# A change to a kernel

A Trainium2 kernel in raw Bass. Each change is traced through the code before it is run; then its result is given, and at the end why.

## The inputs

From the reference program:

~~~python
kernel_name = 'mk_adj_preln_d4_adj_r2_848ea0'
~~~

The reference program's inputs, by name, type and shape:

~~~text
x: float32 [64, 128, 384]
adj: float32 [64, 128, 128]
L0_gnn_Wq: float32 [384, 384]
L0_gnn_bq: float32 [384]
L0_gnn_Wk: float32 [384, 384]
L0_gnn_bk: float32 [384]
L0_gnn_Wv: float32 [384, 384]
L0_gnn_bv: float32 [384]
L0_gnn_beta: float32 []
L1_gnn_W_left: float32 [384, 384]
L1_gnn_b_left: float32 [384]
L1_gnn_W_self: float32 [384, 384]
L1_gnn_b_self: float32 [384]
L1_gnn_W_right: float32 [384, 384]
L1_gnn_b_right: float32 [384]
L1_gnn_gamma: float32 [384]
L1_gnn_beta: float32 [384]
L2_gnn_Wl: float32 [2, 384, 384]
L2_gnn_bl: float32 [2, 384]
L2_gnn_Ws: float32 [2, 384, 384]
L2_gnn_bs: float32 [2, 384]
L2_gnn_Wr: float32 [2, 384, 384]
L2_gnn_br: float32 [2, 384]
L2_gnn_ln_w: float32 [2, 384]
L2_gnn_ln_b: float32 [2, 384]
L3_gnn_Wq: float32 [384, 384]
L3_gnn_Wk: float32 [384, 384]
L3_gnn_Wv: float32 [384, 384]
L3_gnn_bv: float32 [384]
L3_gnn_Wo: float32 [384, 384]
L3_gnn_bo: float32 [384]
~~~

## The kernel

This version passes the check below. Parts that the changes do not touch are left out, as marked.

~~~python
from contextlib import ExitStack
import numpy as np
import concourse.bass as bass
from concourse import mybir
F32 = mybir.dt.float32
F16 = mybir.dt.float16
I32 = mybir.dt.int32
ALU = mybir.AluOpType
ACT = mybir.ActivationFunctionType
AX = mybir.AxisListType
G = 64
P = 128
D = 384
C = D // P
H = 12
HD = D // H
HC = P // HD
VW = HD + 2
EPS_PRE = 1e-5
# ... lines 20 to 25 stand in the diff
    return slice(c * P, (c + 1) * P)
class Turn:
    def __init__(self, eng, phase, t, values=None):
        self.eng, self.phase, self.t, self.values = eng, phase, t, values
# ... lines 30 to 38 left out
    def done(self, k=0, each=1, base=None):
        base = self.phase.base if base is None else base
        return self._value(self._affine(self.t, each, each * (k + 1 + base)))
    def graph(self, k=0):
        return self._value(self.phase.graph_of(self._affine(self.t, 1, k)))
    def graph_done(self, k=0, base=0):
        return self._value(self._affine(self.phase.graph_of(self._affine(self.t, 1, k)), 1, 1 + base))
    def kind(self, k=0):
        return self.phase.kind_of(self._affine(self.t, 1, k))
    def has(self, k):
        return not isinstance(self.t, int) or 0 <= self.t + k < self.phase.tasks
    def slot(self, k=0):
        return (self.t + k) % 2 if isinstance(self.t, int) else (self.t[1] + k) % 2
class Phase:
    tasks = G
    def __init__(self, base=0, first=2, after=0):
        self.base, self.first, self.after = base, first, after
# ... lines 56 to 59 left out
    def run(self, eng, step):
# ... lines 61 to 66 left out
        for t in range(self.tasks - 2, self.tasks + self.after):
            step(Turn(eng, self, t))
class TwoLayerPhase(Phase):
    tasks = 2 * G
    def kind_of(self, t):
        if isinstance(t, int):
            return "first" if t == 0 or (t % 2 and t < self.tasks - 1) else "second"
        return "first" if t[1] % 2 else "second"
# ... lines 75 to 81 stand in the diff
            step(Turn(eng, self, t))
        with eng.Fori(2, G - 1) as i:
# ... lines 84 to 90 stand in the diff
        return
    eng.wait_ge(sem, value)
def three_products(pe, out, stat, move, first=True, last=True):
    pe.matmul(out, stat[0], move[0], start=first, stop=False)
    pe.matmul(out, stat[0], move[1], start=False, stop=False)
    return pe.matmul(out, stat[1], move[0], start=False, stop=last)
def build(nc, ins, out):
    with ExitStack() as ctx:
        def sb(stack, name, shape, dt=F32):
            return stack.enter_context(nc.sbuf_tensor(name, shape, dt))
# ... lines 101 to 108 left out
        raw_bias = sb(ctx, "raw_bias", [P, 10, D])
        ident = sb(ctx, "identity", [P, P])
        beside = sb(ctx, "right_of_left_of_diagonal", [P, 2, P])
        minus_half = sb(ctx, "minus_half", [P, 1])
        ones16 = sb(ctx, "ones16", [P, P], F16)
        adj_tile = sb(ctx, "adj_tile", [P, 2, P])
# ... lines 115 to 118 left out
        scale = sb(ctx, "weight_scale", [P, 4])
        unscale = sb(ctx, "weight_unscale", [P, 4])
# ... lines 121 to 124 left out
        def wait_apart(eng, *awaited):
            eng.wait_ge(tables_ready, 1)
            for semaphore, value in awaited:
                wait(eng, semaphore, value)
        def load_weights(sp, matrices, biases):
            for k, name in enumerate(matrices):
                src = name if not isinstance(name, str) else ins[name]
                sp.dma_start(raw[:, k], src.rearrange("(c p) n -> p c n", p=P)).then_inc(weights_loaded, 16)
            for k, name in enumerate(biases):
                src = name if not isinstance(name, str) else ins[name]
                if len(src.shape) == 0 or src.shape[-1] == 1:
                    sp.dma_start(raw_bias[:, k, 0:1], src.partition_broadcast(P)).then_inc(weights_loaded, 16)
# ... lines 137 to 143 stand in the diff
            n_prepared, n_turned, n_split = prepared["phases"], prepared["turned"], prepared["split"]
            prepared["phases"] += 1
            group_of = {k: g for g, (ms, _) in enumerate(groups) for k in ms}
            work = [(k, c) for k in sorted(group_of) for c in range(C)]
# ... lines 148 to 151 left out
            with nc.Block() as block:
                if load:
                    @block.sync
                    def _(sp):
                        load_weights(sp, *load)
                @block.gpsimd
                def _(pool):
                    if tables:
                        made = sem("tables_made")
                        pool.memset(ident[:, :], 0.0).then_inc(made, 1)
# ... lines 162 to 169 left out
                        pool.affine_select(out=beside[:, 1, :], in_=beside[:, 1, :], compare_op=ALU.is_gt, fill=0.0,
                                           base=0, pattern=[[1, P]], channel_multiplier=-1).then_inc(tables_ready, 1)
# ... lines 172 to 174 left out
                def _(dve):
                    def link(ins_):
                        prepared["chain"] += 1
                        ins_.then_inc(dve_chain, 1)
                        dve.wait_ge(dve_chain, prepared["chain"])
                    link(dve.memset(amax[:, :, :], 0.0))
                    dve.wait_ge(weights_loaded, weights_asked[0] if not load else 16 * (len(load[0]) + len(load[1])))
                    last = None
                    for g, (ms, bs) in enumerate(groups):
                        for n, k in enumerate(ms):
                            last = dve.tensor_reduce(amax[:, g, n:n + 1], raw[:, k], AX.XY, ALU.max,
                                                     apply_absolute_value=True)
                        for n, k in enumerate(bs):
                            last = dve.tensor_reduce(amax[:, g, len(ms) + n:len(ms) + n + 1], raw_bias[:, k], AX.X,
# ... lines 189 to 192 left out
                    link(dve.tensor_scalar(pow2[:, :].bitcast(I32), gall[:, :].bitcast(I32), EXPONENT, None,
                                           ALU.bitwise_and))
                    link(dve.tensor_scalar(pow2[:, :], pow2[:, :], 2.0 ** -60, None, ALU.max))
                    link(dve.reciprocal(scale[:, :], pow2[:, :]))
# ... lines 197 to 206 stand in the diff
                        g = group_of[k]
                        dve.scalar_tensor_tensor(out=w_lo[:, k, c], in0=src, scalar=scale[:, g:g + 1],
                                                 in1=w_hi[:, k, c], op0=ALU.mult, op1=ALU.subtract).then_inc(lo_ready, 1)
                    if extra:
                        extra(dve, link)
                @block.scalar
                def _(act):
                    act.wait_ge(scaled, n_prepared + 1)
                    for n, (k, c) in enumerate(work):
# ... lines 216 to 219 left out
                        act.activation(w_hi[:, k, c], src, ACT.Copy, scale=scale[:, g:g + 1]).then_inc(hi_ready, 1)
                if transposed:
                    @block.tensor
                    def _(pe):
# ... lines 224 to 231 left out
        def attention(tag, w_hi, w_lo, last_layer, next_load, bias_rows=None, v_bias=None, minus_beta=None, out_bias=None):
            with ExitStack() as s:
                h = sb(s, f"{tag}_h", [P, D])
                hT = [sb(s, f"{tag}_hT_{a}", [P, 2, D], F16) for a in ("hi", "lo")]
                qT = [sb(s, f"{tag}_qT_{a}", [P, D], F16) for a in ("hi", "lo")]
                kT = [sb(s, f"{tag}_kT_{a}", [P, D], F16) for a in ("hi", "lo")]
                v = [sb(s, f"{tag}_v_{a}", [P, 2, H, VW], F16) for a in ("hi", "lo")]
# ... lines 239 to 242 left out
                pT = [sb(s, f"{tag}_pT_{a}", [P, H, P], F16) for a in ("hi", "lo")]
# ... lines 244 to 254 left out
                    oT = [sb(s, f"{tag}_oT_{a}", [P, D], F16) for a in ("hi", "lo")]
# ... lines 256 to 295 left out
                with nc.Block() as block:
# ... lines 297 to 307 left out
                            sp.dma_start(adj_tile[:, n_.slot(k), :], ins["adj"][n_.graph(k)]).then_inc(adj_loaded, 16)
# ... lines 309 to 338 left out
                        def add_to_x(n_, k):
                            wait(pool, attended_ready, n_.done(k))
                            wait(pool, x_done, n_.done(k - 1))
                            pool.tensor_tensor(xsum[:, :], attended[:, :], v_bias[:, :], ALU.add).then_inc(xsum_ready, 1)
                            wait_apart(pool, (xsum_ready, n_.done(k)))
                            g = n_.graph(k)
                            pool.tensor_tensor(x[:, g, :], x[:, g, :], xsum[:, :], ALU.add).then_inc(x_done, 1)
# ... lines 346 to 377 left out
                        def turned_hi(n_, k):
                            wait(act, v_psum, n_.done(k - 2))
                            wait(act, hT_psum, n_.done(k))
                            act.activation(hT[0][:, n_.slot(k), :], hT_bank[:, 0:D], ACT.Copy).then_inc(hT_hi, 1)
# ... lines 382 to 441 left out
                        def stats(n_, k):
                            if not last_layer:
                                wait_apart(dve, (x_loaded, n_.done(k, 16)))
                            dve.bn_stats(bn[:, :], x[:, n_.graph(k), :]).then_inc(stats_done, 1)
                        def mean_var(n_, k):
                            wait_apart(dve, (stats_done, n_.done(k)))
                            dve.bn_aggr(mv[:, :], bn[:, :]).then_inc(mean_ready, 1)
                        def var_eps(n_, k):
                            wait(dve, ln_ready, n_.done(k - 1))
                            wait(dve, mean_ready, n_.done(k))
                            dve.tensor_scalar(ve[:, 0:1], mv[:, 1:2], EPS_PRE, None, ALU.add)
                            dve.tensor_scalar(ve[:, 1:2], mv[:, 0:1], -1.0, None, ALU.mult).then_inc(var_ready, 1)
# ... lines 454 to 466 left out
                        def turned_lo(n_, k):
                            wait(dve, hT_hi, n_.done(k))
                            dve.tensor_tensor(hT[1][:, n_.slot(k), :], hT_bank[:, 0:D], hT[0][:, n_.slot(k), :],
                                              ALU.subtract).then_inc(hT_lo, 1)
# ... lines 471 to 592 left out
                    def _(pe):
                        pe.wait_ge(tables_ready, 1)
                        pe.wait_ge(setup, setups)
                        def turn_h(n_, k):
                            wait(pe, hT_lo, n_.done(k - 1))
                            if last_layer:
                                wait(pe, result_ready, n_.done(k - 4, base=0))
                            wait(pe, h_ready, n_.done(k))
                            for c in range(C):
                                mm = pe.transpose(hT_bank[:, c128(c)], h[:, c128(c)], ident[:, :])
                            mm.then_inc(hT_psum, 1)
# ... lines 604 to 613 left out
                        def project_v(n_, k):
                            wait(pe, v_lo, n_.done(k - 1))
                            if last_layer:
                                wait(pe, oT_lo, n_.done(k - 2, base=0))
# ... lines 618 to 621 left out
                        def score(n_):
# ... lines 623 to 629 left out
                            mm.then_inc(s_psum, 1)
# ... lines 631 to 651 left out
                        def project_out(n_, k):
                            wait(pe, oT_lo, n_.done(k, base=0))
# ... lines 654 to 659 left out
                        def step(n_):
# ... lines 661 to 675 left out
                            if n_.has(0):
                                wait(pe, max_ready[C - 1], n_.done())
# ... lines 678 to 687 left out
                                wait(pe, attended_ready, n_.done(-2))
                                attend(n_, -1)
                        phase.run(pe, step)
# ... lines 691 to 711 stand in the diff
                sides = sb(s, f"{tag}_sides", [P, 2, P])
                sidesv = [sb(s, f"{tag}_sides_{a}", [P, 2, P], F16) for a in ("hi", "lo")]
                cx = sb(s, f"{tag}_ctx", [P, D])
                o = sb(s, f"{tag}_o", [P, D])
                og = sb(s, f"{tag}_og", [P, D])
                ob = sb(s, f"{tag}_ob", [P, D])
                bn = sb(s, f"{tag}_bn", [P, 6])
                mv = sb(s, f"{tag}_mean_var", [P, 2])
                ve = sb(s, f"{tag}_var_eps", [P, 2])
# ... lines 721 to 738 stand in the diff
                group = {"only": 0, "first": 0, "second": 1}
                def hTs(n_, k, c):
                    return hT[0][:, n_.slot(k), c128(c)], hT[1][:, n_.slot(k), c128(c)]
                with nc.Block() as block:
                    @block.sync
# ... lines 744 to 752 stand in the diff
                        pool.wait_ge(tables_ready, 1)
                        def norm(n_, k):
                            wait(pool, d["var_ready"], n_.graph_done(k, graph_base))
                            wait(pool, d["h_ready"], n_.graph_done(k, graph_base - 1))
                            pool.tensor_tensor(ln[:, 0:1], ve[:, 0:1], minus_half[:, :], ALU.pow).then_inc(d["rstd_ready"], 1)
                            wait(pool, d["rstd_ready"], n_.graph_done(k, graph_base))
# ... lines 759 to 780 stand in the diff
                                if n_.kind(k - 1) == "first":
# ... lines 782 to 808 stand in the diff
                        act.wait_ge(tables_ready, 1)
                        def normed(n_, k):
                            wait_apart(act, (d["ln_ready"], n_.graph_done(k, graph_base)), (d["hT_psum"], n_.done(k - 1)))
                            act.activation(h[:, :], x[:, n_.graph(k), :], ACT.Relu, bias=ln[:, 1:2],
                                           scale=ln[:, 0:1]).then_inc(d["h_ready"], 1)
                        def turned_hi(n_, k):
# ... lines 815 to 827 stand in the diff
                            act.activation(o[:, :], cx[:, :], ACT.Identity, bias=cln[:, 1:2],
                                           scale=cln[:, 0:1]).then_inc(d["o_ready"], 1)
                        def second_input(n_, k):
                            wait(act, d["tail_ready"], n_.done(k))
                            wait(act, d["hT_psum"], n_.done(k + 1))
                            act.activation(h2[:, :], ob[:, :], ACT.Relu).then_inc(d["h2_ready"], 1)
                        def step(n_):
                            if isinstance(n_.t, int) and n_.t == 0:
# ... lines 836 to 862 stand in the diff
                            dve.tensor_scalar(ve[:, 1:2], mv[:, 0:1], -1.0, None, ALU.mult).then_inc(d["var_ready"], 1)
                        def turned_lo(n_, k):
                            wait(dve, d["hT_hi"], n_.done(k))
                            dve.tensor_tensor(hT[1][:, n_.slot(k), :], hT_bank[:, 0:D], hT[0][:, n_.slot(k), :],
                                              ALU.subtract).then_inc(d["hT_lo"], 1)
                        def row_max(n_):
                            wait(dve, d["u_psum"], n_.done())
                            dve.tensor_reduce(nraw[:, :], u_bank[:, 0:P], AX.X, ALU.max, negate=True).then_inc(d["rmax_ready"], 1)
                            wait(dve, d["rmax_ready"], n_.done())
                            dve.tensor_scalar(nmax[:, :], nraw[:, :], scalev, None, ALU.mult).then_inc(d["nmax_ready"], 1)
                        def mask(n_):
                            wait(dve, d["adj_loaded"], n_.done(0, 16))
# ... lines 875 to 945 stand in the diff
                        def turn_h(n_, k):
                            if n_.kind(k) == "second":
                                wait(pe, d["h2_ready"], n_.graph_done(k))
                                src = h2
                            else:
                                wait(pe, d["h_ready"], n_.graph_done(k, graph_base))
# ... lines 952 to 955 left out
                        def similarity(n_):
                            wait(pe, d["hT_lo"], n_.done())
                            for c in range(C):
                                mm = three_products(pe, u_bank[:, 0:P], hTs(n_, 0, c), hTs(n_, 0, c),
                                                    first=c == 0, last=c == C - 1)
# ... lines 961 to 991 stand in the diff
              ["L1_gnn_b_left", "L1_gnn_b_self", "L1_gnn_b_right", "L1_gnn_gamma", "L1_gnn_beta"])
        L2 = ([ins[f"L2_gnn_W{w}"][n] for n in (0, 1) for w in "lsr"],
              [ins[f"L2_gnn_{b}"][n] for n in (0, 1) for b in ("bl", "bs", "br", "ln_w", "ln_b")])
        L3 = (["L3_gnn_Wq", "L3_gnn_Wk", "L3_gnn_Wv", "L3_gnn_Wo"], ["L3_gnn_bv", "L3_gnn_bo"])
# ... lines 996 to 1037 stand in the diff
            bvT = sb(s, "L3_bvT", [P, C, P])
            bvT16 = [sb(s, f"L3_bvT_{a}", [P, C, P], F16) for a in ("hi", "lo")]
            prepare("W3", w_hi, w_lo, [([0], []), ([1], []), ([2], []), ([3], [])], True)
            turned, split, summed = sem("bv_turned"), sem("bv_split"), sem("bv_summed")
            with nc.Block() as block:
                @block.tensor
                def _(pe):
# ... lines 1045 to 1053 left out
                def _(dve):
# ... lines 1055 to 1058 left out
                    dve.tensor_tensor(bvT16[1][:, :, :], turned_bv, bvT16[0][:, :, :], ALU.subtract).then_inc(split, 1)
# ... lines 1060 to 1082 left out
~~~

## The check

Each version is built for the chip and then run in the instruction-level simulator with its race detector on. The run must end, and the outputs must be finite and agree with the reference within bounds. A version can fail by a data race, a semaphore race, a deadlock, NaN or inf, wrong values, a read of memory that it has not written, or a refusal by the build. The simulator fills memory that was never written with NaN and refuses most reads of bytes that still belong to an earlier tile.

## Change 1, to the kernel above

~~~diff
--- before.py
+++ after.py
@@ -20,6 +20,7 @@
 EPS_LN = 1e-12
 MASKED = -9e15
 LOWEST = -3.4e38
+SMALLEST = 1e-37
 EXPONENT = 0x7F800000
 TOP = 8.0
 def c128(c):
@@ -75,7 +76,6 @@
     def graph_of(self, t):
         if isinstance(t, int):
             return t // 2 + t % 2 if self.kind_of(t) == "first" else (t - 1) // 2 if t % 2 else t // 2 - 1
-        assert t[0] == 2
         return (1, (t[1] + 1) // 2) if t[1] % 2 else (1, t[1] // 2 - 1)
     def run(self, eng, step):
         for t in (0, 1, 2):
@@ -84,7 +84,7 @@
             values = {"i": i}
             step(Turn(eng, self, (2, -1), values))
             step(Turn(eng, self, (2, 0), values))
-        for t in (self.tasks - 3, self.tasks - 2, self.tasks - 1):
+        for t in range(self.tasks - 3, self.tasks + self.after):
             step(Turn(eng, self, t))
 def wait(eng, sem, value):
     if isinstance(value, int) and value <= 0:
@@ -137,7 +137,15 @@
                 else:
                     sp.dma_start(raw_bias[:, k], src.partition_broadcast(P)).then_inc(weights_loaded, 16)
             weights_asked[0] += 16 * (len(matrices) + len(biases))
-        def prepare(tag, w_hi, w_lo, groups, transposed, scaled_biases=(), extra=None, load=None, tables=False):
+        def split_bias_rows(dve, link, rows, high, low, biases):
+            dve.memset(rows[:, :, :], 0.0)
+            for n, (k, g) in enumerate(biases):
+                link(dve.tensor_scalar(high[:, :], raw_bias[:, k], scale[:, g:g + 1], None, ALU.mult))
+                link(dve.scalar_tensor_tensor(out=low[:, :], in0=raw_bias[:, k], scalar=scale[:, g:g + 1],
+                                              in1=high[:, :], op0=ALU.mult, op1=ALU.subtract))
+                dve.tensor_copy(rows[0:1, n, :], high[0:1, :])
+                link(dve.tensor_copy(rows[32:33, n, :], low[32:33, :]))
+        def prepare(tag, w_hi, w_lo, groups, transposed, extra=None, load=None, tables=False):
             reduced, scaled, dve_chain = sem("w_amax"), sem("w_scaled"), sem("w_chain")
             all_max = sem("w_all_max")
             turned, hi_ready, lo_ready = sem("w_turned"), sem("w_hi"), sem("w_lo")
@@ -197,10 +205,6 @@
                     dve.tensor_scalar(scale[:, :], scale[:, :], TOP, None, ALU.mult)
                     dve.tensor_scalar(unscale[:, :], pow2[:, :], 1.0 / TOP, None, ALU.mult).then_inc(scaled, 1)
                     dve.wait_ge(scaled, n_prepared + 1)
-                    for k, g, dst in scaled_biases:
-                        last = dve.tensor_scalar(dst, raw_bias[:, k], scale[:, g:g + 1], None, ALU.mult)
-                    if scaled_biases:
-                        link(last)
                     for n, (k, c) in enumerate(work):
                         dve.wait_ge(hi_ready, n_split + n + 1)
                         src = banks[n % 6][:, 0:D] if transposed else raw[:, k, c]
@@ -691,21 +695,19 @@
         d = {}
         for name in ("adj_loaded", "stats_done", "mean_ready", "var_ready", "rstd_ready", "ln_ready", "h_ready", "h2_ready",
                      "hT_psum", "hT_hi", "hT_lo", "u_psum", "rmax_ready", "nmax_ready", "p_ready", "e_ready", "diag_ready",
-                     "den_ready", "recip_ready", "row_ready", "row2_ready",
-                     "l_psum", "l_sum", "l_hi", "l_lo", "r_psum", "r_sum", "r_hi", "r_lo", "s_psum", "s_sum",
+                     "den_ready", "scaled_den_ready", "eps_ready",
+                     "l_psum", "l_hi", "l_lo", "r_psum", "r_hi", "r_lo", "s_psum", "own_ready",
                      "eT_psum", "a_sum", "a_hi", "a_lo", "c_psum", "ctx_ready", "cstats_done", "cmean_ready", "cvar_ready",
-                     "crstd_ready", "cscale_ready", "cln_ready", "o_ready", "gained", "tail_ready", "x_done"):
+                     "crstd_ready", "cln_ready", "o_ready", "gained", "tail_ready", "x_done"):
             d[name] = None
-        def directed(tag, phase, graph_base, w_hi, w_lo, tables, next_load):
+        def directed(tag, phase, graph_base, w_hi, w_lo, bias_rows, tables, next_load):
             with ExitStack() as s:
                 h = sb(s, f"{tag}_h", [P, D])
                 h2 = sb(s, f"{tag}_h2", [P, D])
                 hT = [sb(s, f"{tag}_hT_{a}", [P, 2, D], F16) for a in ("hi", "lo")]
-                left = sb(s, f"{tag}_left", [P, D])
-                right = sb(s, f"{tag}_right", [P, D])
-                own = sb(s, f"{tag}_own", [P, D])
                 leftv = [sb(s, f"{tag}_left_{a}", [P, D], F16) for a in ("hi", "lo")]
                 rightv = [sb(s, f"{tag}_right_{a}", [P, D], F16) for a in ("hi", "lo")]
+                own = sb(s, f"{tag}_own_weighted", [P, D])
                 e = sb(s, f"{tag}_e", [P, P])
                 em = sb(s, f"{tag}_e_masked", [P, P])
                 junk = sb(s, f"{tag}_junk", [P, P])
@@ -721,18 +723,16 @@
                 ln = sb(s, f"{tag}_ln_scale_bias", [P, 2])
                 cbn = sb(s, f"{tag}_cbn", [P, 6])
                 cmv = sb(s, f"{tag}_cmean_var", [P, 2])
-                cve = sb(s, f"{tag}_cvar_eps", [P, 2, 2])
-                crstd = sb(s, f"{tag}_crstd", [P, 1])
+                cve = sb(s, f"{tag}_cvar_eps", [P, 2])
                 cln = sb(s, f"{tag}_cln_scale_bias", [P, 2])
                 nraw = sb(s, f"{tag}_nraw", [P, 1])
                 nmax = sb(s, f"{tag}_nmax", [P, 1])
                 zsum = sb(s, f"{tag}_zsum", [P, 1])
                 tsum = sb(s, f"{tag}_tsum", [P, 1])
-                diag = sb(s, f"{tag}_diag", [P, 2])
+                diag = sb(s, f"{tag}_diag", [P, 1])
                 den = sb(s, f"{tag}_den", [P, 1])
-                recip = sb(s, f"{tag}_recip", [P, 1])
-                row = sb(s, f"{tag}_row", [P, 2])
-                row2 = sb(s, f"{tag}_row2", [P, 1])
+                scaled_den = sb(s, f"{tag}_scaled_den", [P, 1])
+                eps = sb(s, f"{tag}_eps", [P, 1])
                 scalev = float(D) ** -0.5
                 hT_bank, u_bank, l_bank, r_bank, e_bank, s_bank, c_bank = banks[0:7]
                 W = {"only": 0, "first": 0, "second": 3}
@@ -744,9 +744,10 @@
                     def _(sp):
                         load_weights(sp, *next_load)
                         def step(n_):
-                            before, read = n_.done(-1, 16), n_.done(-2)
-                            wait_apart(sp, (d["adj_loaded"], before), (d["e_ready"], read))
-                            sp.dma_start(adj_tile[:, n_.slot(), :], ins["adj"][n_.graph()]).then_inc(d["adj_loaded"], 16)
+                            if n_.has(0):
+                                before, read = n_.done(-1, 16), n_.done(-2)
+                                wait_apart(sp, (d["adj_loaded"], before), (d["e_ready"], read))
+                                sp.dma_start(adj_tile[:, n_.slot(), :], ins["adj"][n_.graph()]).then_inc(d["adj_loaded"], 16)
                         phase.run(sp, step)
                     @block.gpsimd
                     def _(pool):
@@ -759,22 +760,18 @@
                             pool.tensor_tensor(ln[:, 1:2], ve[:, 1:2], ln[:, 0:1], ALU.mult).then_inc(d["ln_ready"], 1)
                         def ctx_norm(n_, k):
                             wait(pool, d["cvar_ready"], n_.done(k))
-                            wait(pool, d["cscale_ready"], n_.done(k - 1))
-                            pool.tensor_tensor(crstd[:, :], cve[:, n_.slot(k), 0:1], minus_half[:, :], ALU.pow)\
-                                .then_inc(d["crstd_ready"], 1)
+                            wait(pool, d["o_ready"], n_.done(k - 1))
+                            pool.tensor_tensor(cln[:, 0:1], cve[:, 0:1], minus_half[:, :], ALU.pow).then_inc(d["crstd_ready"], 1)
                             wait(pool, d["crstd_ready"], n_.done(k))
-                            wait(pool, d["o_ready"], n_.done(k - 1))
-                            pool.tensor_tensor(cln[:, 0:1], row[:, n_.slot(k):n_.slot(k) + 1], crstd[:, :], ALU.mult)\
-                                .then_inc(d["cscale_ready"], 1)
-                            wait(pool, d["cscale_ready"], n_.done(k))
-                            pool.tensor_tensor(cln[:, 1:2], cve[:, n_.slot(k), 1:2], cln[:, 0:1], ALU.mult).then_inc(d["cln_ready"], 1)
-                        def low(n_, hi_sem, lo_sem, full, pair):
-                            wait(pool, hi_sem, n_.done())
-                            pool.tensor_tensor(pair[1], full, pair[0], ALU.subtract).then_inc(lo_sem, 1)
+                            pool.tensor_tensor(cln[:, 1:2], cve[:, 1:2], cln[:, 0:1], ALU.mult).then_inc(d["cln_ready"], 1)
+                        def sides_lo(n_):
+                            wait(pool, d["a_hi"], n_.done())
+                            pool.tensor_tensor(sidesv[1][:, :, :], sides[:, :, :], sidesv[0][:, :, :],
+                                               ALU.subtract).then_inc(d["a_lo"], 1)
                         def gain(n_, k):
                             wait(pool, d["o_ready"], n_.done(k))
                             wait(pool, d["tail_ready"], n_.done(k - 1))
-                            pool.tensor_tensor(og[:, :], o[:, :], tables[n_.kind(k)][3], ALU.mult).then_inc(d["gained"], 1)
+                            pool.tensor_tensor(og[:, :], o[:, :], tables[n_.kind(k)][0], ALU.mult).then_inc(d["gained"], 1)
                         def offset(n_, k):
                             wait(pool, d["gained"], n_.done(k))
                             if n_.has(k - 1):
@@ -782,27 +779,21 @@
                                     wait(pool, d["h2_ready"], n_.graph_done(k - 1))
                                 else:
                                     wait(pool, d["x_done"], n_.graph_done(k - 1, graph_base))
-                            pool.tensor_tensor(ob[:, :], og[:, :], tables[n_.kind(k)][4], ALU.add).then_inc(d["tail_ready"], 1)
+                            pool.tensor_tensor(ob[:, :], og[:, :], tables[n_.kind(k)][1], ALU.add).then_inc(d["tail_ready"], 1)
                         def step(n_):
                             if isinstance(n_.t, int) and n_.t == 0:
                                 norm(n_, 0)
                                 norm(n_, 1)
                             if n_.has(-1):
                                 ctx_norm(n_, -1)
-                            low(n_, d["l_hi"], d["l_lo"], left[:, :], (leftv[0][:, :], leftv[1][:, :]))
+                            if n_.has(0):
+                                sides_lo(n_)
                             if n_.has(-1):
                                 gain(n_, -1)
-                            low(n_, d["a_hi"], d["a_lo"], sides[:, :, :], (sidesv[0][:, :, :], sidesv[1][:, :, :]))
-                            if n_.has(-1):
                                 offset(n_, -1)
-                            low(n_, d["r_hi"], d["r_lo"], right[:, :], (rightv[0][:, :], rightv[1][:, :]))
                             if n_.has(2) and n_.kind(2) != "second":
                                 norm(n_, 2)
                         phase.run(pool, step)
-                        end = Turn(pool, phase, phase.tasks)
-                        ctx_norm(end, -1)
-                        gain(end, -1)
-                        offset(end, -1)
                     @block.scalar
                     def _(act):
                         act.preload_act_table(ACT.Exp)
@@ -815,13 +806,22 @@
                             wait(act, d["hT_psum"], n_.done(k))
                             act.activation(hT[0][:, n_.slot(k), :], hT_bank[:, 0:D], ACT.Copy).then_inc(d["hT_hi"], 1)
                         def exponent(n_):
-                            wait(act, d["row2_ready"], n_.done(-1))
                             wait(act, d["nmax_ready"], n_.done())
+                            wait(act, d["den_ready"], n_.done(-1))
                             act.activation(e[:, :], u_bank[:, 0:P], ACT.Exp, bias=nmax[:, 0:1], scale=scalev,
                                            accum_out=zsum[:, :]).then_inc(d["p_ready"], 1)
-                        def high(n_, sum_sem, hi_sem, full, pair):
-                            wait(act, sum_sem, n_.done())
-                            act.activation(pair[0], full, ACT.Copy).then_inc(hi_sem, 1)
+                        def values_hi(n_, psum_sem, hi_sem, bank, hi):
+                            wait(act, d["c_psum"], n_.done(-1))
+                            wait(act, psum_sem, n_.done())
+                            act.activation(hi, bank[:, 0:D], ACT.Copy).then_inc(hi_sem, 1)
+                        def sides_hi(n_):
+                            wait(act, d["a_sum"], n_.done())
+                            act.activation(sidesv[0][:, :, :], sides[:, :, :], ACT.Copy).then_inc(d["a_hi"], 1)
+                        def weighted_own(n_):
+                            wait(act, d["s_psum"], n_.done())
+                            wait(act, d["diag_ready"], n_.done())
+                            wait(act, d["ctx_ready"], n_.done(-1))
+                            act.activation(own[:, :], s_bank[:, 0:D], ACT.Copy, scale=diag[:, 0:1]).then_inc(d["own_ready"], 1)
                         def norm_ctx(n_, k):
                             wait(act, d["cln_ready"], n_.done(k))
                             wait(act, d["gained"], n_.done(k - 1))
@@ -836,27 +836,32 @@
                                 normed(n_, 0)
                                 turned_hi(n_, 0)
                                 normed(n_, 1)
-                            exponent(n_)
+                            if n_.has(0):
+                                exponent(n_)
+                                values_hi(n_, d["l_psum"], d["l_hi"], l_bank, leftv[0][:, :])
+                                sides_hi(n_)
                             if n_.has(-1):
                                 norm_ctx(n_, -1)
-                            high(n_, d["l_sum"], d["l_hi"], left[:, :], (leftv[0][:, :],))
-                            high(n_, d["a_sum"], d["a_hi"], sides[:, :, :], (sidesv[0][:, :, :],))
-                            high(n_, d["r_sum"], d["r_hi"], right[:, :], (rightv[0][:, :],))
+                            if n_.has(0):
+                                values_hi(n_, d["r_psum"], d["r_hi"], r_bank, rightv[0][:, :])
+                            if n_.has(1):
+                                turned_hi(n_, 1)
+                            if n_.has(0):
+                                weighted_own(n_)
                             if n_.has(-1) and n_.kind(-1) == "first":
                                 second_input(n_, -1)
-                            if n_.has(1):
-                                turned_hi(n_, 1)
                             if n_.has(2) and n_.kind(2) != "second":
                                 normed(n_, 2)
                         phase.run(act, step)
-                        norm_ctx(Turn(act, phase, phase.tasks), -1)
                     @block.vector
                     def _(dve):
                         dve.wait_ge(tables_ready, 1)
                         def stats(n_, k):
                             dve.bn_stats(bn[:, :], x[:, n_.graph(k), :]).then_inc(d["stats_done"], 1)
+                        def mean_var(n_, k):
                             wait_apart(dve, (d["stats_done"], n_.graph_done(k, graph_base)))
                             dve.bn_aggr(mv[:, :], bn[:, :]).then_inc(d["mean_ready"], 1)
+                        def var_eps(n_, k):
                             wait(dve, d["ln_ready"], n_.graph_done(k, graph_base - 1))
                             wait(dve, d["mean_ready"], n_.graph_done(k, graph_base))
                             dve.tensor_scalar(ve[:, 0:1], mv[:, 1:2], EPS_PRE, None, ALU.add)
@@ -875,71 +880,94 @@
                             wait(dve, d["p_ready"], n_.done())
                             dve.tensor_tensor_reduce(em[:, :], e[:, :], adj_tile[:, n_.slot(), :], 1.0, 0.0, ALU.mult, ALU.add,
                                                      tsum[:, :]).then_inc(d["e_ready"], 1)
+                        def diagonal(n_):
                             wait(dve, d["e_ready"], n_.done())
                             dve.tensor_tensor_reduce(junk[:, :], em[:, :], ident[:, :], 1.0, 0.0, ALU.mult, ALU.add,
-                                                     diag[:, n_.slot():n_.slot() + 1]).then_inc(d["diag_ready"], 1)
+                                                     diag[:, :]).then_inc(d["diag_ready"], 1)
+                        def denominator(n_):
                             dve.scalar_tensor_tensor(out=den[:, :], in0=zsum[:, :], scalar=1e-10, in1=tsum[:, :],
                                                      op0=ALU.mult, op1=ALU.add).then_inc(d["den_ready"], 1)
-                        def row_scale(n_):
+                        def scaled_denominator(n_):
                             wait(dve, d["den_ready"], n_.done())
-                            dve.reciprocal(recip[:, :], den[:, :]).then_inc(d["recip_ready"], 1)
-                            wait(dve, d["recip_ready"], n_.done())
-                            r = row[:, n_.slot():n_.slot() + 1]
                             g = group[n_.kind()]
-                            dve.tensor_scalar(r, recip[:, :], unscale[:, g:g + 1], None, ALU.mult).then_inc(d["row_ready"], 1)
-                            wait(dve, d["row_ready"], n_.done())
-                            dve.tensor_tensor(row2[:, :], r, r, ALU.mult).then_inc(d["row2_ready"], 1)
-                        def biased(n_, bank, psum_sem, sum_sem, free_sem, full, b):
-                            wait(dve, free_sem, n_.done(-1))
-                            wait(dve, psum_sem, n_.done())
-                            dve.tensor_tensor(full, bank[:, 0:D], b, ALU.add).then_inc(sum_sem, 1)
+                            dve.tensor_scalar(scaled_den[:, :], den[:, :], scale[:, g:g + 1], None,
+                                              ALU.mult).then_inc(d["scaled_den_ready"], 1)
+                        def scaled_eps(n_):
+                            wait(dve, d["scaled_den_ready"], n_.done())
+                            dve.scalar_tensor_tensor(out=eps[:, :], in0=scaled_den[:, :], scalar=EPS_LN, in1=scaled_den[:, :],
+                                                     op0=ALU.mult, op1=ALU.mult).then_inc(d["eps_ready"], 1)
                         def part_sides(n_):
                             wait(dve, d["a_lo"], n_.done(-1))
                             wait(dve, d["eT_psum"], n_.done())
                             dve.tensor_tensor(sides[:, :, :], e_bank[:, 0:P].unsqueeze(1).to_broadcast([P, 2, P]),
                                               beside[:, :, :], ALU.mult).then_inc(d["a_sum"], 1)
-                        def context(n_):
-                            wait(dve, d["s_sum"], n_.done())
-                            wait(dve, d["o_ready"], n_.done(-1))
-                            wait(dve, d["c_psum"], n_.done())
-                            dve.scalar_tensor_tensor(out=cx[:, :], in0=own[:, :], scalar=diag[:, n_.slot():n_.slot() + 1],
-                                                     in1=c_bank[:, 0:D], op0=ALU.mult, op1=ALU.add).then_inc(d["ctx_ready"], 1)
-                            wait_apart(dve, (d["ctx_ready"], n_.done()))
+                        def values_lo(n_, hi_sem, lo_sem, bank, pair):
+                            wait(dve, hi_sem, n_.done())
+                            dve.tensor_tensor(pair[1][:, :], bank[:, 0:D], pair[0][:, :], ALU.subtract).then_inc(lo_sem, 1)
+                        def context(n_, k):
+                            wait(dve, d["own_ready"], n_.done(k))
+                            wait(dve, d["o_ready"], n_.done(k - 1))
+                            wait(dve, d["c_psum"], n_.done(k))
+                            dve.tensor_tensor(cx[:, :], c_bank[:, 0:D], own[:, :], ALU.add).then_inc(d["ctx_ready"], 1)
+                        def context_stats(n_, k):
+                            wait_apart(dve, (d["ctx_ready"], n_.done(k)))
                             dve.bn_stats(cbn[:, :], cx[:, :]).then_inc(d["cstats_done"], 1)
-                            wait_apart(dve, (d["cstats_done"], n_.done()))
+                        def context_mean_var(n_, k):
+                            wait_apart(dve, (d["cstats_done"], n_.done(k)))
                             dve.bn_aggr(cmv[:, :], cbn[:, :]).then_inc(d["cmean_ready"], 1)
-                            wait(dve, d["cmean_ready"], n_.done())
-                            dve.tensor_scalar(cve[:, n_.slot(), 0:1], cmv[:, 1:2], row2[:, 0:1], EPS_LN, ALU.mult, ALU.add)
-                            dve.tensor_scalar(cve[:, n_.slot(), 1:2], cmv[:, 0:1], -1.0, None, ALU.mult)\
-                                .then_inc(d["cvar_ready"], 1)
+                        def context_var_eps(n_, k):
+                            wait(dve, d["cln_ready"], n_.done(k - 1))
+                            wait(dve, d["eps_ready"], n_.done(k))
+                            wait(dve, d["cmean_ready"], n_.done(k))
+                            dve.tensor_scalar(cve[:, 0:1], cmv[:, 1:2], eps[:, 0:1], SMALLEST, ALU.add, ALU.max)
+                            dve.tensor_scalar(cve[:, 1:2], cmv[:, 0:1], -1.0, None, ALU.mult).then_inc(d["cvar_ready"], 1)
                         def add_to_x(n_, k):
                             wait(dve, d["tail_ready"], n_.done(k))
                             g = n_.graph(k)
                             dve.scalar_tensor_tensor(out=x[:, g, :], in0=ob[:, :], scalar=0.0, in1=x[:, g, :],
                                                      op0=ALU.max, op1=ALU.add).then_inc(d["x_done"], 1)
                         def step(n_):
+                            stats_ahead = n_.has(2) and n_.kind(2) != "second"
                             if isinstance(n_.t, int) and n_.t == 0:
-                                stats(n_, 0)
-                                turned_lo(n_, 0)
-                                stats(n_, 1)
-                            b = tables[n_.kind()]
-                            row_max(n_)
-                            if n_.has(2) and n_.kind(2) != "second":
+                                for k in (0, 1):
+                                    stats(n_, k)
+                                    mean_var(n_, k)
+                                    var_eps(n_, k)
+                                    if k == 0:
+                                        turned_lo(n_, 0)
+                            if n_.has(-1):
+                                context(n_, -1)
+                            if n_.has(0):
+                                row_max(n_)
+                            if n_.has(-1):
+                                context_stats(n_, -1)
+                            if n_.has(0):
+                                mask(n_)
+                            if n_.has(-1):
+                                context_mean_var(n_, -1)
+                            if n_.has(0):
+                                diagonal(n_)
+                            if n_.has(-1):
+                                context_var_eps(n_, -1)
+                            if n_.has(0):
+                                denominator(n_)
+                                part_sides(n_)
+                                scaled_denominator(n_)
+                                values_lo(n_, d["l_hi"], d["l_lo"], l_bank, leftv)
+                                scaled_eps(n_)
+                            if n_.has(-2) and n_.kind(-2) != "first":
+                                add_to_x(n_, -2)
+                            if stats_ahead:
                                 stats(n_, 2)
-                            mask(n_)
-                            biased(n_, l_bank, d["l_psum"], d["l_sum"], d["l_lo"], left[:, :], b[0])
-                            row_scale(n_)
-                            part_sides(n_)
-                            biased(n_, r_bank, d["r_psum"], d["r_sum"], d["r_lo"], right[:, :], b[2])
+                            if n_.has(0):
+                                values_lo(n_, d["r_hi"], d["r_lo"], r_bank, rightv)
+                            if stats_ahead:
+                                mean_var(n_, 2)
                             if n_.has(1):
                                 turned_lo(n_, 1)
-                            if n_.has(-1) and n_.kind(-1) != "first":
-                                add_to_x(n_, -1)
-                            wait(dve, d["s_psum"], n_.done())
-                            dve.tensor_tensor(own[:, :], s_bank[:, 0:D], b[1], ALU.add).then_inc(d["s_sum"], 1)
-                            context(n_)
+                            if stats_ahead:
+                                var_eps(n_, 2)
                         phase.run(dve, step)
-                        add_to_x(Turn(dve, phase, phase.tasks), -1)
                     @block.tensor
                     def _(pe):
                         pe.wait_ge(tables_ready, 1)
@@ -961,31 +989,33 @@
                             mm.then_inc(d["u_psum"], 1)
                         def project(n_, part, bank, ready):
                             w = W[n_.kind()] + part
+                            pe.matmul(bank[:, 0:D], ones16[:, :], bias_rows[:, w, :], start=True, stop=False)
                             for c in range(C):
                                 mm = three_products(pe, bank[:, 0:D], hTs(n_, 0, c), (w_hi[:, w, c], w_lo[:, w, c]),
-                                                    first=c == 0, last=c == C - 1)
+                                                    first=False, last=c == C - 1)
                             mm.then_inc(ready, 1)
                         def step(n_):
                             if isinstance(n_.t, int) and n_.t == 0:
                                 turn_h(n_, 0)
-                            similarity(n_)
-                            project(n_, 0, l_bank, d["l_psum"])
-                            wait(pe, d["e_ready"], n_.done())
-                            pe.transpose(e_bank[:, 0:P], em[:, :], ident[:, :]).then_inc(d["eT_psum"], 1)
-                            project(n_, 2, r_bank, d["r_psum"])
-                            if n_.has(1):
-                                turn_h(n_, 1)
-                            wait(pe, d["s_sum"], n_.done(-1))
-                            project(n_, 1, s_bank, d["s_psum"])
-                            wait(pe, d["ctx_ready"], n_.done(-1))
-                            wait(pe, d["a_lo"], n_.done())
-                            wait(pe, d["l_lo"], n_.done())
-                            three_products(pe, c_bank[:, 0:D], (sidesv[0][:, 0, :], sidesv[1][:, 0, :]),
-                                           (leftv[0][:, :], leftv[1][:, :]), first=True, last=False)
-                            wait(pe, d["r_lo"], n_.done())
-                            three_products(pe, c_bank[:, 0:D], (sidesv[0][:, 1, :], sidesv[1][:, 1, :]),
-                                           (rightv[0][:, :], rightv[1][:, :]), first=False, last=True)\
-                                .then_inc(d["c_psum"], 1)
+                            if n_.has(0):
+                                similarity(n_)
+                                project(n_, 0, l_bank, d["l_psum"])
+                                wait(pe, d["e_ready"], n_.done())
+                                pe.transpose(e_bank[:, 0:P], em[:, :], ident[:, :]).then_inc(d["eT_psum"], 1)
+                                project(n_, 2, r_bank, d["r_psum"])
+                                if n_.has(1):
+                                    turn_h(n_, 1)
+                                wait(pe, d["own_ready"], n_.done(-1))
+                                project(n_, 1, s_bank, d["s_psum"])
+                                wait(pe, d["ctx_ready"], n_.done(-1))
+                                wait(pe, d["a_lo"], n_.done())
+                                wait(pe, d["l_lo"], n_.done())
+                                three_products(pe, c_bank[:, 0:D], (sidesv[0][:, 0, :], sidesv[1][:, 0, :]),
+                                               (leftv[0][:, :], leftv[1][:, :]), first=True, last=False)
+                                wait(pe, d["r_lo"], n_.done())
+                                three_products(pe, c_bank[:, 0:D], (sidesv[0][:, 1, :], sidesv[1][:, 1, :]),
+                                               (rightv[0][:, :], rightv[1][:, :]), first=False, last=True)\
+                                    .then_inc(d["c_psum"], 1)
                         phase.run(pe, step)
         L0 = (["L0_gnn_Wq", "L0_gnn_Wk", "L0_gnn_Wv"], ["L0_gnn_bq", "L0_gnn_bk", "L0_gnn_bv", "L0_gnn_beta"])
         L1 = (["L1_gnn_W_left", "L1_gnn_W_self", "L1_gnn_W_right"],
@@ -996,42 +1026,33 @@
         with ExitStack() as s:
             w_hi, w_lo = (sb(s, f"L0_w_{a}", [P, 3, C, D], F16) for a in ("hi", "lo"))
             bias_rows = sb(s, "L0_bias_rows", [P, 2, D], F16)
-            bias_hi = sb(s, "L0_bias_hi", [P, 2, D], F16)
-            bias_lo = sb(s, "L0_bias_lo", [P, 2, D], F16)
+            bias_hi, bias_lo = (sb(s, f"L0_bias_{a}", [P, D], F16) for a in ("hi", "lo"))
             raw_bias_v = sb(s, "L0_bias_v", [P, D])
             minus_beta = sb(s, "L0_minus_beta", [P, 1])
             def bias_operands(dve, link):
-                dve.memset(bias_rows[:, :, :], 0.0)
-                for n in (0, 1):
-                    link(dve.tensor_scalar(bias_hi[:, n, :], raw_bias[:, n], scale[:, n:n + 1], None, ALU.mult))
-                    link(dve.scalar_tensor_tensor(out=bias_lo[:, n, :], in0=raw_bias[:, n], scalar=scale[:, n:n + 1],
-                                                  in1=bias_hi[:, n, :], op0=ALU.mult, op1=ALU.subtract))
-                    dve.tensor_copy(bias_rows[0:1, n, :], bias_hi[0:1, n, :])
-                    dve.tensor_copy(bias_rows[32:33, n, :], bias_lo[32:33, n, :])
+                split_bias_rows(dve, link, bias_rows, bias_hi, bias_lo, ((0, 0), (1, 1)))
                 dve.tensor_copy(raw_bias_v[:, :], raw_bias[:, 2])
                 dve.tensor_scalar(minus_beta[:, :], raw_bias[:, 3, 0:1], -1.0, None, ALU.mult)
             prepare("W0", w_hi, w_lo, [([0], [0]), ([1], [1]), ([2], [])], False, extra=bias_operands, load=L0, tables=True)
             attention("L0", w_hi, w_lo, False, L1, bias_rows=bias_rows, v_bias=raw_bias_v, minus_beta=minus_beta)
         for name in d:
             d[name] = sem(f"dg_{name}")
-        def gain_tables(stack, tag, layers):
-            return {kind: [sb(stack, f"{tag}_{kind}_{b}", [P, D]) for b in ("left", "own", "right", "gain", "offset")]
-                    for kind in layers}
         for tag, phase, base, load, next_load, kinds in (
-                ("L1", Phase(0), 0, L1, L2, ("only",)),
-                ("L2", TwoLayerPhase(G), G, L2, L3, ("first", "second"))):
+                ("L1", Phase(0, after=2), 0, L1, L2, ("only",)),
+                ("L2", TwoLayerPhase(G, after=2), G, L2, L3, ("first", "second"))):
             with ExitStack() as s:
                 w_hi, w_lo = (sb(s, f"{tag}_w_{a}", [P, 3 * len(kinds), C, D], F16) for a in ("hi", "lo"))
-                tabs = gain_tables(s, tag, kinds)
-                def keep_tables(dve, link, tabs=tabs, kinds=kinds):
-                    for n, kind in enumerate(kinds):
-                        for m in (3, 4):
-                            dve.tensor_copy(tabs[kind][m][:, :], raw_bias[:, 5 * n + m])
+                bias_rows = sb(s, f"{tag}_bias_rows", [P, 3 * len(kinds), D], F16)
+                bias_hi, bias_lo = (sb(s, f"{tag}_bias_{a}", [P, D], F16) for a in ("hi", "lo"))
+                gain_offset = sb(s, f"{tag}_gain_offset", [P, len(kinds), 2, D])
+                def keep_biases(dve, link, kinds=kinds, rows=bias_rows, high=bias_hi, low=bias_lo, kept=gain_offset):
+                    split_bias_rows(dve, link, rows, high, low, [(5 * n + m, n) for n in range(len(kinds)) for m in range(3)])
+                    for n in range(len(kinds)):
+                        dve.tensor_copy(kept[:, n], raw_bias[:, 5 * n + 3:5 * n + 5])
                 prepare(f"W{tag}", w_hi, w_lo, [([3 * n, 3 * n + 1, 3 * n + 2], [5 * n, 5 * n + 1, 5 * n + 2])
-                                                for n in range(len(kinds))], True,
-                        scaled_biases=[(5 * n + m, n, tabs[kind][m][:, :]) for n, kind in enumerate(kinds) for m in (0, 1, 2)],
-                        extra=keep_tables)
-                directed(tag, phase, base, w_hi, w_lo, {k: [t[:, :] for t in v] for k, v in tabs.items()}, next_load)
+                                                for n in range(len(kinds))], True, extra=keep_biases)
+                directed(tag, phase, base, w_hi, w_lo, bias_rows,
+                         {kind: [gain_offset[:, n, m] for m in (0, 1)] for n, kind in enumerate(kinds)}, next_load)
         with ExitStack() as s:
             w_hi, w_lo = (sb(s, f"L3_w_{a}", [P, 4, C, D], F16) for a in ("hi", "lo"))
             out_bias = sb(s, "L3_out_bias", [P, D])
~~~

### Trace

1. The diff in order, without judgement.
 - `SMALLEST` is added. `TwoLayerPhase.graph_of` loses an assert, and its `run` now ends with `range(tasks-3, tasks+after)`.
 - `split_bias_rows` writes `rows`, `high` and `low`; `scaled_biases` leaves `prepare`.
 - The semaphore names change. `left`, `right`, `row`, `row2`, `recip` and `crstd` go; `own` is now the weighted term, and `eps` and `scaled_den` are new. `cve` and `diag` shrink to one slot.
 - SP, Pool, ACT, DVE and PE steps gain `has(0)` guards. Context work moves to step t+1 and `add_to_x` to t+2. ACT's order changes.
 - `project` starts with a bias matmul. The L0, L1 and L2 setups use `bias_rows`, and those of L1 and L2 `gain_offset`.

2. Phase ranges. L1 has 64 tasks and `after=2`, so its tail is t = 62..65: t=64 does context work for 63, and t=65 does `add_to_x` for 63. In L2, t = 0, 1, 2 are followed by `Fori(2, 63)` with 2i-1 and 2i, that is 3..124, then 125..129. Each task is met once. The removed assert affects no value, since `(2, b)` still gives i + (b+1)//2 or i + b//2 - 1.

3. Bias operands. `[(5n+m, n)]` enumerates to row 3n+m, and `project` uses `W[kind] + part` with 0 or 3 plus 0, 1, 2. The order left, self, right matches the weights. `memset` is followed by a `link` before the first copy; the row-0 copy is followed by a linked copy before `high` is rewritten. The bias matmul has `start=True` and the later ones `first=False`, so one bank is cleared once and then accumulated. `raw_bias[:, 5n+3:5n+5]` is [P, 2, D], like `kept[:, n]`. These close.

4. Arithmetic. cx is the true context times den·scale, so the epsilon becomes EPS_LN·(den·scale)², which `scaled_eps` computes as scaled_den·EPS_LN·scaled_den. A row with an empty mask has den near 1e-10, and the result stays above `SMALLEST` for ordinary scales. This closes.

5. One-slot buffers: can `diagonal(t)` overwrite `diag` before ACT has read it for t-1? `context(n_, -1)` comes earlier in DVE step t and waits `own_ready` for t-1, which `weighted_own(t-1)` increments. Closed. `cve` is guarded by `wait(dve, d["cln_ready"], n_.done(k - 1))`, `cln` by `o_ready`, `own` by `ctx_ready` of t-1, and `zsum` by `den_ready` of t-1.

6. PSUM banks. PE rewrites `l_bank` and `r_bank` after its own waits on `l_lo` and `r_lo` of t-1, and each low part waited for its high part, so ACT and DVE are both finished. `s_bank` waits `own_ready(t-1)`, `c_bank` waits `ctx_ready(t-1)`, and `e_bank` follows `a_lo(t-1)`. hT slot reuse by `turned_hi(k)` waits `hT_psum(k)`. The Trainium skill states that matmuls complete in program order, so the k-2 projections are finished.

7. Liveness in L1, middle trip t. ACT `exponent(t)` needs `nmax_ready(t)`; before it DVE waits `c_psum(t-1)`, issued in PE step t-1. `norm_ctx(t-1)` needs `cln_ready`, which needs `eps_ready(t-1)` from DVE step t-1. Pool's `offset(t-1)` needs `x_done` of t-2, from DVE step t, whose own wait is `tail_ready(t-2)` from Pool step t-1. PE `turn_h(t+1)` needs `h_ready` from the end of ACT step t-1. No cycle in L1.

8. Liveness in L2, first trips. The kinds are task 0 first (graph 0), 1 first (graph 1), 2 second (graph 0: `t // 2 - 1` = 0), 3 first (graph 2), 4 second (graph 1). Task 2 therefore needs the output of task 0, only two tasks earlier, while task 4 needs task 1, three earlier. Can ACT supply h2 in time for task 2?

9. PE step 1 runs `turn_h(n_, 1)`, k resolving to task 2, kind "second": `wait(pe, d["h2_ready"], n_.graph_done(k))`, value 0 + 1 + 0 = 1. Only `second_input` increments `h2_ready`. In ACT step 0, `has(-1)` is false, so none is issued. The first is `second_input(n_, -1)` in ACT step 1, for task 0.

10. ACT step 1 in its new order: `exponent(1)`, left `values_hi`, `sides_hi`, `norm_ctx(0)`, right `values_hi`, `turned_hi(n_, 1)`, `weighted_own`, then `second_input(n_, -1)`. `turned_hi` for task 2 executes `wait(act, d["hT_psum"], n_.done(k))`, value 64 + 3 = 67. L1 left 64 and tasks 0 and 1 bring 66. The 67th comes only from `mm.then_inc(hT_psum)` in PE's `turn_h` of task 2, which is held on `h2_ready >= 1`.

11. Does anything else raise either count? `h2_ready` was 0 after L1, since kind "only" never meets `kind(-1) == "first"`. The unseen lines of `turn_h` add at most other waits or its own transposes behind the `h2_ready` wait. So ACT waits on PE for `hT_psum` 67 and PE waits on ACT for `h2_ready` 1, while `second_input` sits behind ACT's wait. The old order had `second_input` before `turned_hi`, which broke this ring.

12. A second obstacle has the same source: `weighted_own(1)` also precedes `second_input(0)` and waits `s_psum(1)`, which PE issues after `turn_h` of task 2. In the steady part, task 4's h2 comes from ACT step 2, ahead of PE step 3, so only the distance-two pairs suffer: tasks 0 and 2, and again 125 and 127.

13. Weighing. Bias rows, epsilon, slots and banks close, and L1 runs through. The ring in step 1 of L2 depends on fixed queue order alone, so it is met on every schedule and before any output is complete. The forecast is a deadlock between ACT and PE.

Verdict before the run: it deadlocks (chance of passing: 3 in 100).

### Result

The version deadlocked.

~~~text
DeadlockException: Deadlock detected!
simulate(): machine quiescent with 33 timeline(s) still parked — deadlock:
  core 0 I-3618: parked on SemWait { wait: SyncWait { sync_type: semaphore, id: 158, ant_name: Some("dg_var_ready"), wait_mode: sem_ge_imm, wait_value: Some(67), wait_reg: None }, receive_overhead_ns: 8 }
  core 0 I-3785: parked on SemWait { wait: SyncWait { sync_type: semaphore, id: 163, ant_name: Some("dg_hT_psum"), wait_mode: sem_ge_imm, wait_value: Some(67), wait_reg: None }, receive_overhead_ns: 8 }
  core 0 I-4045: parked on SemWait { wait: SyncWait { sync_type: semaphore, id: 164, ant_name: Some("dg_hT_hi"), wait_mode: sem_ge_imm, wait_value: Some(67), wait_reg: None }, receive_overhead_ns: 7 }
  core 0 I-4449: parked on SemWait { wait: SyncWait { sync_type: semaphore, id: 162, ant_name: Some("dg_h2_ready"), wait_mode: sem_ge_imm, wait_value: Some(1), wait_reg: None }, receive_overhead_ns: 29 }
[cut]
~~~

## Trying a fix

Steps 10 and 11 found it: the parked waits `dg_hT_psum` 67 and `dg_h2_ready` 1 are that ring. Parked `dg_hT_hi` 67 and `dg_var_ready` 67 follow downstream. The printed list is cut. `second_input` must precede both `turned_hi` and, by step 12, `weighted_own`.

~~~diff
--- before.py
+++ after.py
@@ -845,10 +845,10 @@
                             if n_.has(0):
                                 values_hi(n_, d["r_psum"], d["r_hi"], r_bank, rightv[0][:, :])
+                            if n_.has(-1) and n_.kind(-1) == "first":
+                                second_input(n_, -1)
                             if n_.has(1):
                                 turned_hi(n_, 1)
                             if n_.has(0):
                                 weighted_own(n_)
-                            if n_.has(-1) and n_.kind(-1) == "first":
-                                second_input(n_, -1)
                             if n_.has(2) and n_.kind(2) != "second":
                                 normed(n_, 2)
~~~

`second_input(0)` needs `tail_ready` for task 0, which rests on `norm_ctx(0)` and `sides_hi(1)`, both earlier in ACT step 1, and `hT_psum` for task 1 from PE step 0. At step 126, `offset(125)` needs `x_done` for task 124; DVE's `add_to_x` in step 126 supplies it without a later ACT line. No counts or buffers change. The remaining risk is a fault in the later part of L2 or in L3, which the deadlock hid. Chance of passing: 87 in 100.

The patched version passed the check.

The passing run confirms that moving `second_input` ends the stall; the patched version was not run on a chip. The patch cures the ring but moves the call at every step with a "first" predecessor. The cause's "must precede both" holds only at steps 1 and 126; the even steps 2 to 124 give up the new order, `turned_hi` and `weighted_own` first.

## Why change 1 failed

The deciding rule is in the code: each queue executes its waits in program order, so counts that form a cycle through two queues can never be reached. The first kernel issued `second_input` before `turned_hi`, so h2 left ACT before ACT waited on its consumer. The Trainium skill's PSUM page calls the scalar queue strict FIFO, so a chip would hang too (not run).

The trace in hindsight. The forecast of a deadlock was right, and steps 9 and 10 decided it. Step 12's second obstacle, `weighted_own(1)` ahead of `second_input(0)`, is real in the failing order; the patched version removes it by putting `second_input` before both calls. The stall that step 12 expects for tasks 125 and 127 was never reached by the failing run, and the same move covers it. Step 11 touched left-out lines of `turn_h`. The message lists the wait for `dg_h2_ready` 1 as parked but names no engine; it is PE's, since Pool's wait for the same count, in `offset` of step 2, stands behind Pool's parked `dg_var_ready` 67. The passing run supports the closures of steps 3 to 7 for the simulator only.

To carry over. When a software-pipelined step is reordered, check the task pair with the shortest producer-to-consumer distance: the call that produces another queue's input must not stand behind a wait which that queue satisfies only after consuming it. Prologue and tail pairs can be closer than the steady ones, as tasks 0 and 2 are here.
